# A change to a kernel

A Trainium2 kernel in raw Bass. Each change is traced through the code before it is run; then its result is given, and at the end why.

## The inputs

From the reference program:

~~~python
kernel_name = 'mk_gnn_ffn_d2_gnn_r8_2027c5'
~~~

The reference program's inputs, by name, type and shape:

~~~text
x: float32 [1250, 512]
src: int32 [41250]
dst: int32 [41250]
L0_gnn_wc: float32 [512, 512]
L0_gnn_wn: float32 [512, 512]
L0_gnn_bias: float32 [512]
L0_ffn_ln_g: float32 [512]
L0_ffn_ln_b: float32 [512]
L0_ffn_Wq: float32 [512, 512]
L0_ffn_Wk: float32 [512, 512]
L0_ffn_Wv: float32 [512, 512]
L0_ffn_Wo: float32 [512, 512]
L0_ffn_qn_g: float32 [64]
L0_ffn_kn_g: float32 [64]
L0_ffn_gate_W: float32 [512, 8]
L0_ffn_gate_b: float32 [8]
L0_ffn_W1: float32 [8, 512, 256]
L0_ffn_b1: float32 [8, 256]
L0_ffn_W2: float32 [8, 256, 512]
L0_ffn_b2: float32 [8, 512]
L1_gnn_W_self: float32 [512, 512]
L1_gnn_W_neigh: float32 [512, 512]
L1_gnn_bias: float32 [512]
L1_gnn_gamma: float32 [512]
L1_gnn_beta: float32 [512]
L1_ffn_pos_w: float32 [512, 1, 3]
L1_ffn_pos_b: float32 [512]
L1_ffn_qkv_w: float32 [1536, 512]
L1_ffn_qkv_b: float32 [1536]
L1_ffn_wo_w: float32 [512, 512]
L1_ffn_wo_b: float32 [512]
~~~

## The kernel

This version passes the check below. Parts that the changes do not touch are left out, as marked.

~~~python
from contextlib import ExitStack
import concourse.bass as bass
from concourse import mybir
F32 = mybir.dt.float32
F16 = mybir.dt.float16
F32R = mybir.dt.float32r
I32 = mybir.dt.int32
ALU = mybir.AluOpType
ACT = mybir.ActivationFunctionType
AX_X = mybir.AxisListType.X
P = 128
N = 1250
NT = (N + P - 1) // P
NP = NT * P
TAIL = N - (NT - 1) * P
D = 512
KD = D // P
H = 8
DH = D // H
HP = H // 2
NE = 41250
ET = (NE + P - 1) // P
EG = (ET + P - 1) // P
# ... lines 24 to 35 stand in the diff
FF = 256
FB = EX * FF // P
# ... lines 38 to 43 left out
BANK = 512
def pieces(n, most=BANK):
    return [(a, min(most, n - a)) for a in range(0, n, most)]
class Stage:
# ... lines 48 to 50 left out
    def signals(self, names):
        made = [self.nc.alloc_semaphore(name=f"{self.name}_{n}") for n in names.split()]
        if self.m.finished:
            self.nc.clear_and_free_semaphores(self.m.finished)
        self.m.finished = []
        self.ctx.callback(lambda: self.m.finished.extend(made))
        return made
    def sb(self, name, shape, dt=F32):
        return self.ctx.enter_context(self.nc.sbuf_tensor(f"{self.name}_{name}", shape, dt))
    def psum(self, name, shape):
        return self.ctx.enter_context(self.nc.psum_tensor(f"{self.name}_{name}", shape, F32))
def window(t):
    return min(max((t * SLOPE >> 6) - REACH, 0), N - WIN)
def graph_in(nc, m, io, space, wc, own, hi, lo, ahead):
    NC = -(-N // CD)
    CW = CD * NT
    XR, XT = 3, 2
# ... lines 68 to 75 left out
    def whole(c):
        return [j for j in range(NT) if c == min((min((j + 1) * P, N) - 1) // CD, NC - 1)]
# ... lines 78 to 92 stand in the diff
        used.append(counted)
# ... lines 94 to 102 stand in the diff
        part = space("part", 72704, [P, 2, EG, P], I32)
        key = space("key", 75776, [P, 4, EG, P])
        ends = space("ends", 81920, [P, 3, EG * P])
        hot_b = space("hot_b", 86528, [P, HOTS, P], F16)
# ... lines 107 to 109 left out
        base = space("base", 97024, [P, EG])
        worst = space("worst", 97056, [P, 3])
        flag = space("flag", 97088, [1, 2])
        flag_i = space("flag_i", 97120, [1, 1], I32)
        st = space("st", 97152, [P, 5, NT])
        xt = space("xt", 97408, [P, XT, KD, P])
# ... lines 116 to 118 left out
        ps_s = s.psum("ps_s", [P, 2, BANK])
# ... lines 120 to 148 left out
        def _(pool):
# ... lines 150 to 162 left out
            pool.affine_select(out=m.causal[:, :], in_=m.causal[:, :], compare_op=ALU.is_ge, fill=MASKED,
# ... lines 164 to 174 stand in the diff
            dve.memset(raw[:, 1, :, :], N - 1).then_inc(s_blank, 1)
            dve.memset(m.X[:, NT - 1, :], 0.0).then_inc(s_zeroed, 1)
# ... lines 177 to 211 left out
            dve.tensor_copy(ends[:, 0:2, :].rearrange("p n e -> p (n e)"), ps_f[:, 0:2 * EG * P]).then_inc(s_cols, 1)
            dve.wait_ge(s_cols, 1)
# ... lines 214 to 220 stand in the diff
                dve.wait_ge(s_var, NT + 1)
                dve.reciprocal(m.scale[:, :], st[:, 3, :]).then_inc(s_inv, 1)
# ... lines 223 to 240 left out
            with dve.Else():
                for t in range(ET):
                    if t == INVERT_AT:
# ... lines 244 to 250 stand in the diff
                if j:
                    pe.wait_ge(s_kept, j)
# ... lines 253 to 256 left out
            def open_side(kind, n):
                v = side[kind, n]
                if v >= 2:
                    pe.wait_ge(s_side_kept, v - 1)
                return ps_s[:, v % 2, :]
            def turn_rows(t):
                bank = open_side("cols", t)
                pe.wait_ge(s_rows, t + 1)
# ... lines 265 to 283 stand in the diff
                for g in range(EG):
# ... lines 285 to 323 left out
            with pe.Else():
                for t in range(ET):
                    beside(t)
                    for c, lo_d, hi_d in spans(t):
                        if opens[c] == t:
                            if c >= CHUNKS:
# ... lines 330 to 335 stand in the diff
                                       hot_m[:, t % HOTS, (lo_d - window(t)) * NT:(hi_d - window(t)) * NT],
# ... lines 337 to 345 left out
        def _(act):
# ... lines 347 to 386 left out
            def keep_own(t):
                v = side["own", t]
                act.wait_ge(s_side, v + 1)
                act.copy(own[:, t, :], ps_s[:, v % 2, :]).then_inc(s_side_kept, 1)
# ... lines 391 to 394 left out
            for t in range(ET):
# ... lines 396 to 402 left out
                if t in rows_at:
# ... lines 404 to 411 stand in the diff
                        act.copy(m.AT[:, :, c * CD:(c + 1) * CD],
                                 ps_c[:, c % CHUNKS, 0:CW].rearrange("p (d a) -> p a d", a=NT)).then_inc(s_drained, 1)
                for c0, j in flips_at.get(t, ()):
                    keep_flip(j)
SEQ = [9, 0, 8, 1, 7, 2, 6, 3, 5, 4]
# ... lines 417 to 419 left out
def causal_layer(nc, m, io, space, wqkv, gains, QO, KT, V, ahead):
    TN = H * NT
# ... lines 422 to 424 left out
    groups, before = [], [0]
# ... lines 426 to 445 left out
        s_fetched = (s_fetched_0, s_fetched_1)
# ... lines 447 to 450 left out
        ex = [space("ex_big", 61440, [P, 2, NP]), space("ex_small", 61440 + 10240, [P, 2, NP // 2])]
        pt = [space("pt_big", 61440 + 15360, [P, 2, NP]), space("pt_small", 61440 + 25600, [P, 2, NP // 2])]
        qs = space("qs", 92160, [P, 2, NP], F32R)
        kh = space("kh", 102400, [P, 2, NP], F32R)
        kl = space("kl", 112640, [P, 2, NP], F32R)
        qh = space("qh", 122880, [P, NP], F32R)
        ss = space("ss", 146816, [P, 3, 2, H])
        negm = space("negm", 147072, [P, TN])
        rsum = space("rsum", 147392, [P, TN])
        inv = space("inv", 147712, [P, TN])
        banks = s.psum("banks", [P, 8, BANK])
# ... lines 462 to 468 left out
        def logits(n):
            return (banks[:, 3:5, :] if n % 2 else banks[:, 0:3, :]).rearrange("p b c -> p (b c)")
# ... lines 471 to 632 left out
            def normed(t):
                if t >= 2:
                    act.wait_ge(s_turned_x, t - 1)
                act.activation(hn[:, t % 2, :], m.X[:, t, :], ACT.Identity, bias=m.shift[:, t:t + 1],
                               scale=m.scale[:, t:t + 1]).then_inc(s_rows, 1)
# ... lines 638 to 642 left out
            def keep_qk(t, n):
                act.wait_ge(s_qk_turned, 2 * t + n + 1)
                act.activation((KT if n else QO)[:, :, t * P:(t + 1) * P], ps_r(n), ACT.Copy,
                               scale=gains[:, 2 * KD + n:2 * KD + n + 1]).then_inc(s_qk_kept, 1)
            def root(t):
                act.wait_ge(s_summed, 2 * t + 2)
                if t:
                    act.wait_ge(s_inv, t)
                act.activation(ss[:, 1, :, :], ss[:, 0, :, :], ACT.Sqrt, bias=m.eps[:, 1:2]).then_inc(s_root, 1)
            def keep_v(t):
                act.wait_ge(s_v_ps, t + 1)
                act.copy(V[:, t, :], ps_v).then_inc(s_v_kept, 1)
# ... lines 655 to 781 left out
def experts(nc, m, io, space, QO, wo, gw, gb, b1, b2, s_early, early_done, w1, w2, AT, at_kept, ahead):
# ... lines 783 to 807 left out
    with ExitStack() as ctx:
# ... lines 809 to 923 left out
            def keep_own(G, f):
                if G >= 2:
                    act.wait_ge(s_h_ps, h_use["w1", G - 2, EX - 1, 1] + 1)
                keep(G, h_use["own", G, f], yt[:, G % 2, f, :])
# ... lines 928 to 956 left out
        def _(dve):
# ... lines 958 to 993 left out
            for G in range(NG):
# ... lines 995 to 1001 left out
                        gates(G + 1)
# ... lines 1003 to 1046 stand in the diff
        QO = space("tl_QO", 0, [P, KD, NP])
# ... lines 1048 to 1073 stand in the diff
        def place(n):
            return n // (2 * NT), n // NT % 2, n % NT
        def logits(n):
            return banks[:, 3 * (n % 2):3 * (n % 2) + 3, :].rearrange("p b c -> p (b c)")
        def proj_bank(t):
            return banks[:, t % 6, :]
# ... lines 1080 to 1085 stand in the diff
            for i in range(HP):
                for half in range(2):
# ... lines 1088 to 1094 stand in the diff
                                         ).then_inc(s_fetched[half], 16)
# ... lines 1096 to 1107 left out
        def _(pool):
# ... lines 1109 to 1118 stand in the diff
                    op = pool.tensor_tensor(kl[:, half, :], kl[:, half, :].bitcast(F32),
                                            kh[:, half, :].bitcast(F32), ALU.subtract)
                elif step == 2:
                    op = pool.tensor_copy(qh[lower, :], qs[lower, half, :].bitcast(F32))
                elif step == 3:
                    op = pool.tensor_tensor(qs[lower, half, :], qs[lower, half, :].bitcast(F32),
                                            qh[lower, :].bitcast(F32), ALU.subtract)
# ... lines 1126 to 1132 stand in the diff
                pool.wait_ge(s_negm, n + 1)
            def subtract(n):
# ... lines 1135 to 1139 left out
            def normalise(j):
                i, half, t = place(2 * j)
                r = slice(half * DH, (half + 1) * DH)
                pool.wait_ge(s_drained, 2 * j + 2)
                pool.wait_ge(s_kept, NG * (2 * j + 2))
# ... lines 1145 to 1155 stand in the diff
                if 0 <= n - 1 < TN:
                    subtract(n - 1)
                if n >= 5 and n % 2:
                    normalise((n - 5) // 2)
                hi, step = (n + 8) // NT, (n + 8) % NT
                if 0 < hi < 2 * HP and step < 5:
                    stage(hi, step)
                if n - 2 in work_at and work_at[n - 2][0] == "out":
                    t = work_at[n - 2][1]
                    pool.wait_ge(s_job_kept, kept_after[n - 2])
                    pool.tensor_tensor(m.X[:, t, :], m.X[:, t, :], partial[:, t, :], ALU.add).then_inc(s_added, 1)
                    pool.wait_ge(s_added, t + 1)
                if n < NT:
                    pool.tensor_tensor(m.X[:, n, :], m.X[:, n, :], m.wo_b[:, :], ALU.add).then_inc(s_biased, 1)
# ... lines 1170 to 1187 stand in the diff
                mm.then_inc(s_x_turned, 1)
            def project_qk(bank, i, name, c, k):
                a, w = cuts[c]
                f = i + (KD if name == "k" else 0)
                return pe.matmul(bank[:, 0:w], wt[:, k, f * P:(f + 1) * P], ct[:, k, a:a + w],
                                 start=(k == 0), stop=(k == KD - 1))
            def project_v(bank, i, ts):
                for t in ts:
                    to = bank[:, (t - ts[0]) * P:(t - ts[0] + 1) * P]
                    for k in range(KD):
                        pe.matmul(to, ct[:, k, t * P:(t + 1) * P], wt[:, k, 2 * D + i * P:2 * D + (i + 1) * P],
# ... lines 1199 to 1237 stand in the diff
                pe.wait_ge(s_inv, j + 1)
# ... lines 1239 to 1242 left out
                return mm
# ... lines 1244 to 1251 stand in the diff
                for b in range(w // P):
                    mm = pe.transpose(ps_t[:, b * P:(b + 1) * P], ex[:, n % EXS, a + b * P:a + (b + 1) * P],
# ... lines 1254 to 1304 left out
            def project(t):
# ... lines 1306 to 1314 left out
                                   stop=(k == KD - 1))
# ... lines 1316 to 1321 stand in the diff
                if 0 <= back < TN:
# ... lines 1323 to 1352 left out
        def _(act):
            def normed(t):
# ... lines 1355 to 1368 stand in the diff
                for k in range(KD):
                    act.activation(ct[:, k, a:a + w], z[:, k, a + 1:a + w + 1], ACT.Identity, scale=taps[:, k, 1:2],
                                   bias=taps[:, k, 3:4]).then_inc(s_mid, 1)
            def keep_qk(bank, i, name, c, done):
                a, w = cuts[c]
                if name == "q":
                    act.activation(QO[:, i, a:a + w], bank[:, 0:w], ACT.Identity, scale=scale, bias=qb[:, i:i + 1]
                                   ).then_inc(done, 1)
                else:
                    act.activation(KT[:, i % 2, a:a + w], bank[:, 0:w], ACT.Identity, bias=qb[:, KD + i:KD + i + 1]
                                   ).then_inc(done, 1)
            def keep_v(bank, i, ts):
                act.copy(V[:, i % 2, ts[0]:ts[-1] + 1, :],
                         bank[:, 0:len(ts) * P].rearrange("p (t c) -> p t c", c=P)).then_inc(s_job_kept, 1)
            def keep_job(n):
# ... lines 1384 to 1395 left out
                elif kind == "out":
                    act.copy(partial[:, i, :], ps_o).then_inc(s_job_kept, 1)
                else:
# ... lines 1399 to 1423 stand in the diff
                if n >= EXS:
# ... lines 1425 to 1458 left out
            for n in range(TN + 4):
# ... lines 1460 to 1474 left out
                if 0 <= back < TN:
# ... lines 1476 to 1492 stand in the diff
                            dve.wait_ge(s_mid, KD * c + k + 1)
                        else:
                            dve.wait_ge(s_conv, 2 * KD * c + k + 1)
# ... lines 1496 to 1518 stand in the diff
                dve.wait_ge(s_max, n + 1)
# ... lines 1520 to 1543 left out
def graph_out(nc, m, space, hi, lo, own, wn, s_wn, wn_done, spill):
    CUTS = pieces(NP)
    with ExitStack() as ctx:
# ... lines 1547 to 1551 left out
        inv = space("inv0", 104000, [P, NT])
# ... lines 1553 to 1616 left out
        def _(dve):
# ... lines 1618 to 1663 left out
            scales(1)
# ... lines 1665 to 1680 stand in the diff
        agg = space("agg1", 61440, [P, KD, NP])
# ... lines 1682 to 1689 stand in the diff
        sc = space("sc1", 98656, [P, 2, NT])
        inv = space("inv1", 98752, [P, NT])
        tmp = space("tmp1", 98816, [P, NT])
        ps_a = s.psum("ps_a", [P, KD, BANK])
        ps_t = s.psum("ps_t", [P, 2, KD, P])
# ... lines 1695 to 1714 left out
        def _(pe):
            def turn_rows(t):
                pe.wait_ge(s_rows, t + 1)
                if t >= 2:
                    pe.wait_ge(s_cols, t - 1)
                for k in range(KD):
                    mm = pe.transpose(ps_t[:, t % 2, k, :], xn[:, t % XR, k * P:(k + 1) * P], m.identf[:, :])
                mm.then_inc(s_turned, 1)
            def turn_weight(w):
                raw, _out, b = weights[w]
                if w >= KD:
                    pe.wait_ge(s_w_kept, w - KD + 1)
                for k in range(KD):
                    mm = pe.transpose(ps_a[:, w % KD, k * P:(k + 1) * P], raw[:, b, k * P:(k + 1) * P], m.identf[:, :])
                mm.then_inc(s_w_turned, 1)
# ... lines 1730 to 1768 left out
            for t in range(NT):
                if t + 1 < NT:
                    turn_rows(t + 1)
# ... lines 1772 to 1777 stand in the diff
                near(t)
# ... lines 1779 to 1784 stand in the diff
                if t >= XR:
# ... lines 1786 to 1791 left out
            def keep_own(t):
                act.wait_ge(s_own, t + 1)
                act.copy(own[:, t, :], ps_n[:, t % 2, :]).then_inc(s_own_kept, 1)
# ... lines 1795 to 1799 left out
            def root(t):
                act.wait_ge(s_aggr, t + 1)
                act.activation(sc[:, 0, t:t + 1], mv[:, t, 1:2], ACT.Sqrt, bias=m.eps[:, 0:1]).then_inc(s_root, 1)
# ... lines 1803 to 1816 left out
            keep(1)
# ... lines 1818 to 1829 stand in the diff
            def keep_weight(w):
                _raw, out, b = weights[w]
                dve.wait_ge(s_w_turned, w + 1)
                dve.tensor_copy(out[:, :, b * P:(b + 1) * P], ps_a[:, w % KD, :].rearrange("p (k c) -> p k c", k=KD)
                                ).then_inc(s_w_kept, 1)
            def low(t):
                dve.wait_ge(s_high, t + 1)
                dve.tensor_tensor(lo[:, t, :], xn[:, t % XR, :], hi[:, t, :], ALU.subtract).then_inc(s_low_v, 1)
# ... lines 1838 to 1921 left out
class Memory:
    def __init__(self, nc, ctx):
        def sb(name, shape, dt=F32):
            return ctx.enter_context(nc.sbuf_tensor(name, shape, dt))
        self.stages = 0
        self.finished = []
        self.X = sb("X", [P, NT, D])
        self.identf = sb("identf", [P, P])
        self.ident16 = sb("ident16", [P, P], F16)
        self.ruler = sb("ruler", [P, RULER], F16)
# ... lines 1932 to 1936 left out
        self.mv = sb("mv", [P, NT, 2])
        self.scale = sb("scale", [P, NT])
        self.shift = sb("shift", [P, NT])
# ... lines 1940 to 1943 left out
def build(nc, io, out):
    with ExitStack() as whole, nc.allow_non_contiguous_dma(reason="vectors of a few hundred elements"):
        m = Memory(nc, whole)
        floor = TOP - nc.sbuf_bytes_remaining
        def space(name, at, shape, dt=F32):
            return nc.alloc_sbuf_tensor_at(name, shape, dt, offset=floor + at)
# ... lines 1950 to 1970 left out
        QO = space("QO", 0, [P, KD, NP])
        KT = space("KT", 20480, [P, KD, NP])
        V = space("V", 40960, [P, NT, D])
        wo = space("wo0", 128000, [P, KD, D])
# ... lines 1975 to 1981 left out
        raw_ws = space("raw_ws", 53248, [P, KD, D])
        raw_wn = space("raw_wn", 90112, [P, KD, D])
        with ExitStack() as ctx:
            g1_in = ctx.enter_context(nc.semaphore("g1_in"))
            f1_in = ctx.enter_context(nc.semaphore("f1_in"))
# ... lines 1987 to 1994 left out
            experts(nc, m, io, space, QO, wo, gw, gb, b1, b2, w1_in, 16 * len(early), w1, w2, AT, at_kept,
# ... lines 1996 to 2012 stand in the diff
        "L1_gnn_gamma", "L1_gnn_beta", "L1_ffn_pos_w", "L1_ffn_pos_b", "L1_ffn_qkv_w", "L1_ffn_qkv_b",
# ... lines 2014 to 2019 left out
    arrays, io = {}, {}
# ... lines 2021 to 2023 left out
        io[name] = nc.dram_tensor(f"in_{name}", a.shape, mybir.dt.from_np(a.dtype), kind="ExternalInput").ap()
# ... lines 2025 to 2028 left out
~~~

## The check

Each version is built for the chip and then run in the instruction-level simulator with its race detector on. The run must end, and the outputs must be finite and agree with the reference within bounds. A version can fail by a data race, a semaphore race, a deadlock, NaN or inf, wrong values, a read of memory that it has not written, or a refusal by the build. The simulator fills memory that was never written with NaN and refuses most reads of bytes that still belong to an earlier tile.

## Change 1, to the kernel above

~~~diff
--- before.py
+++ after.py
@@ -24,12 +24,13 @@
 HOTS = 8
 CD = 51
 CHUNKS = 3
-WIN = 32
+WIN = 24
 SLOPE = 248
-REACH = 14
+REACH = 10
 LATER = 3
 RULER = 512
-INVERT_AT = 70
+INVERT_AT = 46
+LOW_AFTER = 12
 AWAY = 1 << 20
 TOP = 229344
 EX = 8
@@ -78,15 +79,15 @@
     flips_at = {}
     for c in range(NC):
         flips_at.setdefault(min(closes[c] + LATER, ET - 1), []).extend((c, j) for j in whole(c))
-    rows_at = {72 + 20 * t: t for t in range(NT)}
-    cols_at = {76 + 20 * t: t for t in range(NT)}
-    own_at = {82 + 20 * t: t for t in range(NT)}
-    side, order = {}, []
+    rows_at = {56 + 25 * t: t for t in range(NT)}
+    cols_at = {60 + 25 * t: t for t in range(NT)}
+    own_at = {65 + 25 * t + 5 * k: (t, k) for t in range(NT) for k in range(KD)}
+    side = {}
     for t in range(ET):
         for kind, at in (("cols", cols_at), ("own", own_at)):
-            if t in at:
-                side[kind, at[t]] = len(order)
-                order.append((kind, at[t]))
+            if t in at and (kind, at[t][0] if kind == "own" else at[t]) not in side:
+                side[kind, at[t][0] if kind == "own" else at[t]] = len(side)
+    by_pool = [t for t in range(HOTS, ET) if t % HOTS and t % 5 in (1, 3)]
     used, counted = [], 1
     for t in range(ET):
         counted += closes[spans(t)[-1][0]] != t
@@ -94,9 +95,9 @@
     with ExitStack() as ctx:
         s = Stage(nc, m, ctx, "gi")
         (s_made, s_zeroed, s_blank, s_edges, s_nodes, s_small, s_wc, s_base, s_split, s_flag, s_keyed, s_cols,
-         s_lined, s_flagged, s_onehot, s_used, s_closed, s_drained, s_flipped, s_kept, s_shift, s_mean, s_var, s_inv,
+         s_lined, s_flagged, s_onehot, s_half_hot, s_used, s_closed, s_drained, s_flipped, s_kept, s_shift, s_mean, s_var, s_inv,
          s_scaled, s_rows, s_high, s_low, s_side, s_side_kept) = s.signals(
-            "made zeroed blank edges nodes small wc base split flag keyed cols lined flagged onehot used closed "
+            "made zeroed blank edges nodes small wc base split flag keyed cols lined flagged onehot half_hot used closed "
             "drained flipped kept shift mean var inv scaled rows high low side side_kept")
         ruler_i = space("ruler_i", 67584, [P, RULER], I32)
         raw = space("raw", 69632, [P, 2, EG, P], I32)
@@ -164,11 +165,26 @@
                                base=0, pattern=[[-1, P]], channel_multiplier=1).then_inc(s_made, 1)
             pool.affine_select(out=m.padded[:, NT - 1:NT], in_=m.padded[:, NT - 1:NT], compare_op=ALU.is_ge,
                                fill=1.0, base=TAIL - 1, pattern=[[0, 1]], channel_multiplier=-1).then_inc(s_made, 1)
-            pool.wait_ge(s_inv, 1)
-            pool.tensor_tensor(m.shift[:, :], st[:, 1, :], m.scale[:, :], ALU.mult).then_inc(s_scaled, 1)
-            for t in range(NT):
+            def half_hot(t):
+                pool.wait_ge(s_used, used[t - HOTS])
+                if by_pool.index(t):
+                    pool.wait_ge(s_half_hot, by_pool.index(t))
+                pool.tensor_scalar(hot_b[:, t % HOTS, :], m.ruler[:, 0:P], ends[:, 0, t:t + 1], None, ALU.is_equal
+                                   ).then_inc(s_half_hot, 1)
+            def shifts():
+                pool.wait_ge(s_inv, 1)
+                pool.tensor_tensor(m.shift[:, :], st[:, 1, :], m.scale[:, :], ALU.mult).then_inc(s_scaled, 1)
+            def low(t):
                 pool.wait_ge(s_high, t + 1)
                 pool.tensor_tensor(lo[:, t, :], xn[:, t % XR, :], hi[:, t, :], ALU.subtract).then_inc(s_low, 1)
+            pool.wait_ge(s_cols, 1)
+            for t in range(ET):
+                if t in by_pool:
+                    half_hot(t)
+                if t == INVERT_AT + HOTS:
+                    shifts()
+                if t - LOW_AFTER in rows_at:
+                    low(rows_at[t - LOW_AFTER])
         @block.vector
         def _(dve):
             dve.memset(raw[:, 0, :, :], AWAY).then_inc(s_blank, 1)
@@ -214,7 +230,8 @@
             dve.wait_ge(s_flagged, 1)
             dve.wait_ge(s_base, 6)
             def one_hot(u, b_of, m_of, width):
-                dve.tensor_scalar(hot_b[:, u, :], m.ruler[:, 0:P], b_of, None, ALU.is_equal)
+                if b_of is not None:
+                    dve.tensor_scalar(hot_b[:, u, :], m.ruler[:, 0:P], b_of, None, ALU.is_equal)
                 dve.tensor_scalar(hot_m[:, u, 0:width], m.ruler[:, 0:width], m_of, None, ALU.is_equal
                                   ).then_inc(s_onehot, 1)
             def invert():
@@ -244,7 +261,7 @@
                         invert()
                     if t >= HOTS:
                         dve.wait_ge(s_used, used[t - HOTS])
-                    one_hot(t % HOTS, ends[:, 0, t:t + 1], ends[:, 1, t:t + 1], WIN * NT)
+                    one_hot(t % HOTS, None if t in by_pool else ends[:, 0, t:t + 1], ends[:, 1, t:t + 1], WIN * NT)
         @block.tensor
         def _(pe):
             def flip(j):
@@ -265,19 +282,21 @@
                 for k in range(KD):
                     mm = pe.transpose(bank[:, k * P:(k + 1) * P], xn[:, t % XR, k * P:(k + 1) * P], m.identf[:, :])
                 mm.then_inc(s_side, 1)
-            def own_rows(t):
-                bank = open_side("own", t)
-                if t == 0:
-                    pe.wait_ge(s_wc, 16)
-                pe.wait_ge(s_side_kept, side["cols", t] + 1)
-                for k in range(KD):
-                    mm = pe.matmul(bank[:, :], xt[:, t % XT, k, :], wc[:, k, :], start=(k == 0), stop=(k == KD - 1))
-                mm.then_inc(s_side, 1)
+            def own_rows(t, k):
+                bank = ps_s[:, side["own", t] % 2, :]
+                if k == 0:
+                    open_side("own", t)
+                    if t == 0:
+                        pe.wait_ge(s_wc, 16)
+                    pe.wait_ge(s_side_kept, side["cols", t] + 1)
+                mm = pe.matmul(bank[:, :], xt[:, t % XT, k, :], wc[:, k, :], start=(k == 0), stop=(k == KD - 1))
+                if k == KD - 1:
+                    mm.then_inc(s_side, 1)
             def beside(t):
                 if t in cols_at:
                     turn_rows(cols_at[t])
                 if t in own_at:
-                    own_rows(own_at[t])
+                    own_rows(*own_at[t])
             pe.wait_ge(s_made, 3)
             pe.wait_ge(s_split, 5)
             for n in range(2):
@@ -330,6 +349,8 @@
                                 pe.wait_ge(s_drained, c - CHUNKS + 1)
                             pe.matmul(ps_c[:, c % CHUNKS, 0:CW], none[:, :], m.ruler[:, 0:CW], start=True, stop=False)
                     pe.wait_ge(s_onehot, t + 1)
+                    if t in by_pool:
+                        pe.wait_ge(s_half_hot, by_pool.index(t) + 1)
                     for c, lo_d, hi_d in spans(t):
                         mm = pe.matmul(ps_c[:, c % CHUNKS, (lo_d - c * CD) * NT:(hi_d - c * CD) * NT],
                                        hot_b[:, t % HOTS, :],
@@ -404,8 +425,8 @@
                     normed(rows_at[t])
                 if t in cols_at:
                     keep_cols(cols_at[t])
-                if t in own_at:
-                    keep_own(own_at[t])
+                if t in own_at and own_at[t][1] == KD - 1:
+                    keep_own(own_at[t][0])
                 for c in range(NC):
                     if closes[c] == t:
                         act.wait_ge(s_closed, c + 1)
@@ -1003,44 +1024,52 @@
                 dve.wait_ge(s_x_free, x_use[EX - 1, tiles(G)[-1]] + 1)
                 for t in tiles(G):
                     dve.bn_stats(m.stats[:, t, :], m.X[:, t, :])
-def top_layer(nc, m, io, space, raw_qk, raw_v, taps, qb, s_ahead, ahead_done, out):
+def top_layer(nc, m, io, space, wt, taps, qb, out):
     TN = H * NT
     LEFT, EXS, TOPS, PTS = 2, 3, 4, 4
+    ALONE = 3
+    BY_ACT, BY_DVE = (0, 2, 4), (0, 2, 4)
     groups = pieces(NP)
     NG = len(groups)
     cuts = pieces(NP)
     scale = float(D) ** -0.5
     v_groups = [range(0, 4), range(4, 8), range(8, NT)]
-    turns = [0, KD, 2 * KD, 1, KD + 1, 2 * KD + 1, 2, KD + 2, 2 * KD + 2, 3, KD + 3, 2 * KD + 3]
+    first_qk = [("k", 0), ("q", 0), ("k", 1), ("k", 2), ("q", 1), ("q", 2)]
     qk_jobs = [[("q", 0)], [("k", 0)], [("q", 1)], [("k", 1)], [("q", 2), ("k", 2)]]
     work_at, kept_after, jobs_before = {}, {}, {}
+    qk_done = [None]
+    for v, ts in enumerate(v_groups):
+        work_at[1 + v] = ("v", 0, ts)
     for i in range(1, HP):
-        for v, job in enumerate(qk_jobs):
-            work_at[2 * NT * (i - 1) + 1 + 2 * v] = ("qk", i, job)
-        for v, ts in enumerate(v_groups):
-            work_at[2 * NT * (i - 1) + 11 + 2 * v] = ("v", i, ts)
+        at = 2 * NT * (i - 1) + (5 if i == 1 else 1)
+        for job in qk_jobs:
+            work_at[at] = ("qk", i, job)
+            at += 2
+        qk_done.append(at - 2)
+        for ts in v_groups:
+            work_at[at] = ("v", i, ts)
+            at += 2
     EARLY = 8
     for b in range(KD):
         work_at[57 + 2 * b] = ("wo", b, None)
     for t in range(EARLY):
         work_at[65 + 2 * t] = ("out", t, None)
-    evictions, jobs = len(v_groups), len(v_groups)
+    evictions, jobs = 0, 0
     for n in range(TN + 4):
         kept_after[n - 1], jobs_before[n] = evictions, jobs
         if n in work_at:
             jobs += 1
             evictions += len(work_at[n][2]) if work_at[n][0] == "qk" else 1
-    qk_kept = [None] + [kept_after[2 * NT * (i - 1) + 1 + 2 * (len(qk_jobs) - 1)] for i in range(1, HP)]
-    v_kept = [len(v_groups)] + [kept_after[2 * NT * (i - 1) + 11 + 2 * (len(v_groups) - 1)] for i in range(1, HP)]
+    qk_kept = [None] + [kept_after[n] for n in qk_done[1:]]
     qkv_jobs = jobs_before[57]
     with ExitStack() as ctx:
         s = Stage(nc, m, ctx, "tl")
-        (s_zn, s_w_turned, s_w_kept, s_x_turned, s_x_kept, s_edge, s_tapped, s_mid, s_conv, s_first, s_first_kept,
-         s_job, s_job_kept, s_wo_in, s_added, s_staged_k,
+        (s_zn_a, s_zn_p, s_x_turned, s_x_kept_a, s_x_kept_v, s_edge, s_tapped, s_mid, s_conv, s_first, s_first_kept,
+         s_job, s_job_kept, s_wo_in, s_added,
          s_fetched_0, s_fetched_1, s_staged, s_scored, s_max, s_negm, s_read, s_max2, s_topped, s_exp, s_rest,
          s_sum, s_inv, s_blank, s_probs, s_turned, s_kept, s_weighed, s_drained, s_normed, s_biased,
          s_projected, s_final, s_stored) = s.signals(
-            "zn w_turned w_kept x_turned x_kept edge tapped mid conv first first_kept job job_kept wo_in added staged_k "
+            "zn_a zn_p x_turned x_kept_a x_kept_v edge tapped mid conv first first_kept job job_kept wo_in added "
             "fetched_0 fetched_1 staged scored max negm read max2 topped exp rest sum inv blank probs turned kept "
             "weighed drained normed biased projected final stored")
         s_fetched = (s_fetched_0, s_fetched_1)
@@ -1048,26 +1077,25 @@
         KT = space("tl_KT", 20480, [P, 2, NP])
         V = space("tl_V", 30720, [P, 2, NT, P])
         ct = space("tl_ct", 40960, [P, KD, NP])
-        wt = space("tl_wt", 61440, [P, KD, 3 * D])
+        wo = space("tl_wo", 102400, [P, KD, D])
+        z = space("tl_z", 61440, [P, KD, NP + 2])
+        zn = space("tl_zn", 82944, [P, 3, D])
+        kh = space("tl_kh", 61440, [P, 2, NP], F32R)
+        kl = space("tl_kl", 71680, [P, 2, NP], F32R)
+        qs = space("tl_qs", 81920, [P, 2, NP], F32R)
+        qh = space("tl_qh", 92160, [P, NP], F32R)
+        spread_to = space("tl_spread", 97280, [P, 2, 2 * P])
+        ot = space("tl_ot", 99328, [P, 2, 2 * P])
+        ex = space("tl_ex", 126976, [P, EXS, NP])
+        left = space("tl_left", 142336, [P, LEFT, N])
+        pt = space("tl_pt", 152352, [P, PTS, NP])
+        m8 = space("tl_m8", 173312, [P, TOPS, 16])
+        e16 = space("tl_e16", 173568, [P, 2, 16])
+        negm = space("tl_negm", 173696, [P, TN])
+        rsum = space("tl_rsum", 174016, [P, TN])
+        inv = space("tl_inv", 174336, [P, TN])
         raw_wo = (m.bias0, m.bias1, m.gamma1, m.beta1)
         partial = space("tl_partial", 40960, [P, EARLY, D])
-        wo = space("tl_wo", 61440, [P, KD, D])
-        z = space("tl_z", 96256, [P, KD, NP + 2])
-        zn = space("tl_zn", 86016, [P, 3, D])
-        qs = space("tl_qs", 86016, [P, 2, NP], F32R)
-        kh = space("tl_kh", 96256, [P, 2, NP], F32R)
-        kl = space("tl_kl", 106496, [P, 2, NP], F32R)
-        qh = space("tl_qh", 116736, [P, NP], F32R)
-        ex = space("tl_ex", 121856, [P, EXS, NP])
-        left = space("tl_left", 137216, [P, LEFT, N])
-        pt = space("tl_pt", 147232, [P, PTS, NP])
-        spread_to = space("tl_spread", 167712, [P, 2, 2 * P])
-        ot = space("tl_ot", 169760, [P, 2, 2 * P])
-        m8 = space("tl_m8", 171808, [P, TOPS, 16])
-        e16 = space("tl_e16", 172064, [P, 2, 16])
-        negm = space("tl_negm", 172192, [P, TN])
-        rsum = space("tl_rsum", 172512, [P, TN])
-        inv = space("tl_inv", 172832, [P, TN])
         banks = s.psum("banks", [P, 8, BANK])
         ps_t, ps_o = banks[:, 6, :], banks[:, 7, :]
         block = ctx.enter_context(nc.Block())
@@ -1080,6 +1108,12 @@
         def chunk_tiles(c):
             a, w = cuts[c]
             return min((a + w) // P + 1, NT)
+        def wait_kept(engine, rows):
+            by_dve = sum(1 for t in BY_DVE if t < rows)
+            if by_dve:
+                engine.wait_ge(s_x_kept_v, by_dve)
+            if rows > by_dve:
+                engine.wait_ge(s_x_kept_a, rows - by_dve)
         @block.sync
         def _(sp):
             sp.wait_ge(s_first_kept, 6)
@@ -1088,7 +1122,7 @@
                     r = slice(half * DH, (half + 1) * DH)
                     if i:
                         sp.wait_ge(s_job_kept, qk_kept[i])
-                        sp.wait_ge(s_scored, (2 * i + half - 1) * NT)
+                        sp.wait_ge(s_scored, 2 * (2 * i + half - 1) * NT)
                     for arrived, rows in ((kl, KT[r, i % 2:i % 2 + 1, :]), (qs, QO[r, i:i + 1, :])):
                         for to in range(2):
                             sp.dma_start(arrived[to * DH:(to + 1) * DH, half:half + 1, :].bitcast(F32), rows
@@ -1109,10 +1143,10 @@
             upper, lower = slice(0, DH), slice(DH, P)
             def stage(hi, step):
                 half = hi % 2
-                if step == (2 if hi == 0 else 0):
+                if step == 0:
                     pool.wait_ge(s_fetched[half], 64 * (hi // 2) + 64)
                     if hi >= 2:
-                        pool.wait_ge(s_scored, (hi - 1) * NT)
+                        pool.wait_ge(s_scored, 2 * (hi - 1) * NT)
                 if step == 0:
                     op = pool.tensor_copy(kh[:, half, :], kl[:, half, :].bitcast(F32))
                 elif step == 1:
@@ -1126,7 +1160,7 @@
                 else:
                     op = pool.tensor_copy(qs[upper, half, :], qs[upper, half, :].bitcast(F32))
                 op.then_inc(s_staged, 1)
-                pool.wait_ge(s_staged, 5 * hi + step - 1)
+                pool.wait_ge(s_staged, 5 * (hi - 1) + step + 1)
             def negate(n):
                 pool.wait_ge(s_max, n + 1)
                 pool.tensor_scalar(negm[:, n:n + 1], m8[:, n % TOPS, 0:1], -1.0, None, ALU.mult).then_inc(s_negm, 1)
@@ -1145,11 +1179,14 @@
                 pool.tensor_tensor(QO[r, i, t * P:(t + 2) * P], ot[r, j % 2, :], spread_to[r, j % 2, :], ALU.mult
                                    ).then_inc(s_normed, 1)
                 pool.wait_ge(s_normed, j + 1)
-            pool.wait_ge(s_w_kept, 3 * KD)
+            for t in range(NT):
+                if t not in BY_ACT:
+                    if t >= 3:
+                        pool.wait_ge(s_x_turned, t - 2)
+                    pool.tensor_scalar(zn[:, t % 3, :], m.X[:, t, :], m.scale[:, t:t + 1], m.shift[:, t:t + 1],
+                                       ALU.mult, ALU.add).then_inc(s_zn_p, 1)
             pool.memset(ex[:, :, N:NP], 0.0).then_inc(s_blank, 1)
             pool.wait_ge(s_blank, 1)
-            for step in (2, 3, 4):
-                stage(0, step)
             for n in range(TN + 4):
                 if n < TN:
                     negate(n)
@@ -1170,18 +1207,13 @@
                     pool.wait_ge(s_biased, n + 1)
         @block.tensor
         def _(pe):
-            def turn_weight(v):
-                b = turns[v]
-                raw = raw_v[:, b - 2 * KD, :] if b >= 2 * KD else raw_qk[:, b, :]
-                if v >= 2:
-                    pe.wait_ge(s_w_kept, v - 1)
-                for k in range(KD):
-                    mm = pe.transpose(banks[:, v % 2, k * P:(k + 1) * P], raw[:, k * P:(k + 1) * P], m.identf[:, :])
-                mm.then_inc(s_w_turned, 1)
             def turn_rows(t):
-                pe.wait_ge(s_zn, t + 1)
+                if t in BY_ACT:
+                    pe.wait_ge(s_zn_a, BY_ACT.index(t) + 1)
+                else:
+                    pe.wait_ge(s_zn_p, t + 1 - sum(1 for a in BY_ACT if a < t))
                 if t >= 2:
-                    pe.wait_ge(s_x_kept, t - 1)
+                    wait_kept(pe, t - 1)
                 for k in range(KD):
                     mm = pe.transpose(banks[:, 2 + t % 2, k * P:(k + 1) * P], zn[:, t % 3, k * P:(k + 1) * P],
                                       m.identf[:, :])
@@ -1199,39 +1231,50 @@
                                   start=(k == 0), stop=False)
                     mm = pe.matmul(to, m.ones[0:1, :], m.v_b[0:1, i * P:(i + 1) * P], start=False, stop=True)
                 return mm
-            pe.wait_ge(s_ahead, ahead_done)
-            for v in range(3 * KD):
-                turn_weight(v)
-                if 0 <= v - 1 < NT:
-                    turn_rows(v - 1)
-            pe.wait_ge(s_w_kept, 3 * KD)
-            u = 0
-            for job in qk_jobs:
-                for name, c in job:
-                    pe.wait_ge(s_conv, 2 * KD * (c + 1))
-                    if u >= 2:
-                        pe.wait_ge(s_first_kept, u - 1)
-                    for k in range(KD):
-                        mm = project_qk(banks[:, 4 + u % 2, :], 0, name, c, k)
-                    mm.then_inc(s_first, 1)
-                    u += 1
-            for v, ts in enumerate(v_groups):
-                if v >= 2:
-                    pe.wait_ge(s_job_kept, v - 1)
-                project_v(banks[:, 7 - v % 2, :], 0, ts).then_inc(s_job, 1)
+            def first(u):
+                name, c = first_qk[u]
+                pe.wait_ge(s_conv, 2 * KD * (c + 1))
+                if u >= 2:
+                    pe.wait_ge(s_first_kept, u - 1)
+                for k in range(KD):
+                    mm = project_qk(banks[:, 4 + u % 2, :], 0, name, c, k)
+                mm.then_inc(s_first, 1)
+            for t in range(NT - 1):
+                turn_rows(t)
+            first(0)
+            turn_rows(NT - 1)
+            for u in range(1, 4):
+                first(u)
             def scores(n):
                 i, half, t = place(n)
                 if n == 0:
-                    pe.wait_ge(s_staged_k, 2)
-                pe.wait_ge(s_staged, 5 * (n // NT) + 3)
+                    pe.wait_ge(s_first_kept, 4)
+                elif n == 1:
+                    pe.wait_ge(s_first_kept, len(first_qk))
+                elif n == ALONE:
+                    pe.wait_ge(s_fetched[0], 64)
+                elif n >= NT:
+                    pe.wait_ge(s_staged, 5 * (n // NT))
                 if n >= 2:
                     pe.wait_ge(s_exp, n - 1)
                     pe.wait_ge(s_read, n - 1)
-                for part in (kh, kl):
-                    for a, w in pieces(N):
-                        mm = pe.matmul(logits(n)[:, a:a + w], qs[:, half, t * P:(t + 1) * P],
-                                       part[:, half, a:a + w], start=(part is kh), stop=(part is kl))
-                mm.then_inc(s_scored, 1)
+                if n < NT:
+                    for at, (a, w) in zip((0, 1, 0), pieces(N)):
+                        r = slice(at * DH, (at + 1) * DH)
+                        if at and n >= ALONE:
+                            q, k = qs[r, 0, :].bitcast(F32), kl[r, 0, :].bitcast(F32)
+                        else:
+                            q, k = QO[0:DH, 0, :], KT[0:DH, 0, :]
+                        mm = pe.matmul(logits(n)[:, a:a + w], q[:, t * P:(t + 1) * P], k[:, a:a + w],
+                                       start=True, stop=True)
+                        if a:
+                            mm.then_inc(s_scored, 1)
+                else:
+                    for part in (kh, kl):
+                        for a, w in pieces(N):
+                            mm = pe.matmul(logits(n)[:, a:a + w], qs[:, half, t * P:(t + 1) * P],
+                                           part[:, half, a:a + w], start=(part is kh), stop=(part is kl))
+                    mm.then_inc(s_scored, 2)
             def spread(j):
                 i, half, t = place(2 * j)
                 r = slice(half * DH, (half + 1) * DH)
@@ -1244,8 +1287,6 @@
             def turn(n, g):
                 if g == 0:
                     pe.wait_ge(s_probs, n + 1)
-                    if n == 0:
-                        pe.wait_ge(s_job_kept, len(v_groups))
                 if NG * n + g:
                     pe.wait_ge(s_kept, NG * n + g)
                 a, w = groups[g]
@@ -1316,6 +1357,8 @@
                 mm.then_inc(s_projected, 1)
             pe.wait_ge(s_blank, 1)
             scores(0)
+            first(4)
+            first(5)
             for n in range(TN + 3):
                 back = n - 2
                 even = n >= 4 and n % 2 == 0
@@ -1355,14 +1398,14 @@
                 if t >= 3:
                     act.wait_ge(s_x_turned, t - 2)
                 act.activation(zn[:, t % 3, :], m.X[:, t, :], ACT.Identity, bias=m.shift[:, t:t + 1],
-                               scale=m.scale[:, t:t + 1]).then_inc(s_zn, 1)
+                               scale=m.scale[:, t:t + 1]).then_inc(s_zn_a, 1)
             def keep_rows(t):
                 act.wait_ge(s_x_turned, t + 1)
                 act.copy(z[:, :, t * P + 1:(t + 1) * P + 1],
-                         banks[:, 2 + t % 2, :].rearrange("p (k c) -> p k c", k=KD)).then_inc(s_x_kept, 1)
+                         banks[:, 2 + t % 2, :].rearrange("p (k c) -> p k c", k=KD)).then_inc(s_x_kept_a, 1)
             def middle(c):
                 a, w = cuts[c]
-                act.wait_ge(s_x_kept, chunk_tiles(c))
+                wait_kept(act, chunk_tiles(c))
                 act.wait_ge(s_tapped, 1)
                 if c == len(cuts) - 1:
                     act.wait_ge(s_edge, 2)
@@ -1399,25 +1442,18 @@
                     act.wait_ge(s_job, qkv_jobs)
                     act.copy(wo[:, :, i * P:(i + 1) * P], ps_o.rearrange("p (k c) -> p k c", k=KD)
                              ).then_inc(s_job_kept, 1)
-            normed(0)
-            normed(1)
-            for t in range(NT):
-                if t + 2 < NT:
-                    normed(t + 2)
-                keep_rows(t)
-                for c in range(len(cuts)):
-                    if t == chunk_tiles(c) - 1 and c < len(cuts) - 1:
-                        middle(c)
-            middle(len(cuts) - 1)
-            u = 0
-            for job in qk_jobs:
-                for name, c in job:
-                    act.wait_ge(s_first, u + 1)
-                    keep_qk(banks[:, 4 + u % 2, :], 0, name, c, s_first_kept)
-                    u += 1
-            for v, ts in enumerate(v_groups):
-                act.wait_ge(s_job, v + 1)
-                keep_v(banks[:, 7 - v % 2, :], 0, ts)
+            for t in BY_ACT:
+                normed(t)
+                if t and t - 1 not in BY_DVE:
+                    keep_rows(t - 1)
+            for c in range(len(cuts)):
+                for t in range(BY_ACT[-1] + 1, NT):
+                    if (chunk_tiles(c - 1) if c else 0) <= t < chunk_tiles(c):
+                        keep_rows(t)
+                middle(c)
+            for u, (name, c) in enumerate(first_qk):
+                act.wait_ge(s_first, u + 1)
+                keep_qk(banks[:, 4 + u % 2, :], 0, name, c, s_first_kept)
             def exponentials(n):
                 act.wait_ge(s_read, n + 1)
                 act.wait_ge(s_negm, n + 1)
@@ -1476,17 +1512,17 @@
                     keep(back, 2)
         @block.vector
         def _(dve):
-            def keep_weight(v):
-                dve.wait_ge(s_w_turned, v + 1)
-                dve.tensor_copy(wt[:, :, turns[v] * P:(turns[v] + 1) * P],
-                                banks[:, v % 2, :].rearrange("p (k c) -> p k c", k=KD)).then_inc(s_w_kept, 1)
+            def keep_rows(t):
+                dve.wait_ge(s_x_turned, t + 1)
+                dve.tensor_copy(z[:, :, t * P + 1:(t + 1) * P + 1],
+                                banks[:, 2 + t % 2, :].rearrange("p (k c) -> p k c", k=KD)).then_inc(s_x_kept_v, 1)
             def sides(c):
                 a, w = cuts[c]
                 if c == len(cuts) - 1:
-                    dve.wait_ge(s_x_kept, NT)
+                    wait_kept(dve, NT)
                     dve.memset(z[:, :, N + 1:NP + 2], 0.0).then_inc(s_edge, 1)
                     dve.wait_ge(s_edge, 2)
-                dve.wait_ge(s_x_kept, chunk_tiles(c))
+                wait_kept(dve, chunk_tiles(c))
                 for v, tap in enumerate((0, 2)):
                     for k in range(KD):
                         if v == 0:
@@ -1496,23 +1532,17 @@
                         dve.scalar_tensor_tensor(out=ct[:, k, a:a + w], in0=z[:, k, a + tap:a + tap + w],
                                                  scalar=taps[:, k, tap:tap + 1], in1=ct[:, k, a:a + w],
                                                  op0=ALU.mult, op1=ALU.add).then_inc(s_conv, 1)
-            dve.wait_ge(s_ahead, ahead_done)
             dve.memset(z[:, :, 0:1], 0.0).then_inc(s_edge, 1)
             dve.tensor_scalar(qb[:, 0:KD], qb[:, 0:KD], scale, None, ALU.mult)
             dve.tensor_scalar(taps[:, :, 1:2], taps[:, :, 1:2], 1.0, None, ALU.add).then_inc(s_tapped, 1)
-            for v in range(3 * KD):
-                keep_weight(v)
+            for t in BY_DVE:
+                keep_rows(t)
             dve.wait_ge(s_edge, 1)
             for c in range(len(cuts)):
                 sides(c)
-            dve.wait_ge(s_fetched[0], 64)
-            dve.tensor_copy(kh[:, 0, :], kl[:, 0, :].bitcast(F32)).then_inc(s_staged_k, 1)
-            dve.wait_ge(s_staged_k, 1)
-            dve.tensor_tensor(kl[:, 0, :], kl[:, 0, :].bitcast(F32), kh[:, 0, :].bitcast(F32), ALU.subtract
-                              ).then_inc(s_staged_k, 1)
             def largest(n):
                 lf = left[:, n % LEFT, :]
-                dve.wait_ge(s_scored, n + 1)
+                dve.wait_ge(s_scored, 2 * n + 2)
                 if n >= TOPS:
                     dve.wait_ge(s_sum, n - TOPS + 1)
                 dve.max(m8[:, n % TOPS, 0:8], logits(n)[:, 0:N]).then_inc(s_max, 1)
@@ -1665,16 +1695,16 @@
             for t in range(8, NT):
                 add(t)
             scales(2)
-def graph_last(nc, m, space, raw_ws, raw_wn, s_weights, weights_done, ahead):
+def graph_last(nc, m, space, raw_ws, raw_wn, s_weights, weights_done, ahead, raw_next, next_w):
     CUTS = pieces(NP)
     XR, XT = 3, 2
     with ExitStack() as ctx:
         s = Stage(nc, m, ctx, "gz")
         (s_rows, s_high, s_low_v, s_low_p, s_turned, s_cols, s_own, s_own_kept, s_summed, s_kept_v, s_kept_a, s_near,
          s_added, s_biased, s_inv, s_seen, s_aggr, s_root, s_step, s_done, s_seen2, s_aggr2, s_root2, s_step2, s_mv,
-         s_dev, s_scaled, s_w_turned, s_w_kept) = s.signals(
+         s_dev, s_scaled, s_w_turned, s_w_kept, s_next_turned, s_next_kept) = s.signals(
             "rows high low_v low_p turned cols own own_kept summed kept_v kept_a near added biased inv seen aggr "
-            "root step done seen2 aggr2 root2 step2 mv dev scaled w_turned w_kept")
+            "root step done seen2 aggr2 root2 step2 mv dev scaled w_turned w_kept next_turned next_kept")
         hi = space("hi1", 0, [P, NT, D], F16)
         lo = space("lo1", 10240, [P, NT, D], F16)
         own = space("own1", 20480, [P, NT, D])
@@ -1682,8 +1712,8 @@
         xn = space("xn1", 81920, [P, XR, D])
         xt = space("xt1", 40960, [P, XT, KD, P])
         h = space("h1", 45056, [P, 3, D])
-        ws = space("ws", 144384, [P, KD, D])
-        wn = space("wn1", 152576, [P, KD, D])
+        ws = space("ws", 152576, [P, KD, D])
+        wn = space("wn1", 160768, [P, KD, D])
         weights = [(raw_ws, ws, b) for b in range(KD)] + [(raw_wn, wn, b) for b in range(KD)]
         st = space("st1", 98304, [P, NT, 6])
         mv = space("mv1", 98560, [P, NT, 2])
@@ -1772,6 +1802,15 @@
                 own_rows(t)
                 if t < KD:
                     turn_weight(KD + t)
+            def turn_next(v):
+                if v == 0:
+                    pe.wait_ge(ahead[0], 16 * len(ahead[1]))
+                    pe.wait_ge(s_cols, NT)
+                if v >= 2:
+                    pe.wait_ge(s_next_kept, v - 1)
+                for k in range(KD):
+                    mm = pe.transpose(ps_t[:, v % 2, k, :], raw_next[:, v, k * P:(k + 1) * P], m.identf[:, :])
+                mm.then_inc(s_next_turned, 1)
             gather(0)
             gather(1)
             for t in range(0, 4):
@@ -1779,6 +1818,10 @@
             gather(2)
             for t in range(4, NT):
                 near(t)
+                if t < NT - 1:
+                    turn_next(t - 4)
+            for v in range(NT - 5, 3 * KD):
+                turn_next(v)
         @block.scalar
         def _(act):
             def normed(t):
@@ -1818,12 +1861,21 @@
             for t in range(0, 4):
                 root(t)
             keep(2)
+            def keep_next(v):
+                act.wait_ge(s_next_turned, v + 1)
+                act.copy(next_w[:, :, v * P:(v + 1) * P], ps_t[:, v % 2, :, :]).then_inc(s_next_kept, 1)
             for t in range(4, 8):
                 root(t)
+                if t < 7:
+                    keep_next(t - 4)
             roots(0)
             roots(1)
-            for t in range(8, NT):
-                root(t)
+            root(8)
+            for v in range(3, 8):
+                keep_next(v)
+            root(9)
+            for v in range(8, 3 * KD):
+                keep_next(v)
             roots(2)
         @block.vector
         def _(dve):
@@ -1996,17 +2048,17 @@
                     (g1_in, [(raw_ws[:, :, :], rows_of(io["L1_gnn_W_self"])),
                              (raw_wn[:, :, :], rows_of(io["L1_gnn_W_neigh"]))]))
             m.AT = AT
-            raw_qk = space("raw_qk", 128000, [P, 2 * KD, D])
-            raw_v = space("raw_v", 160768, [P, KD, D])
+            raw_qkv = space("raw_qkv", 128000, [P, 3 * KD, D])
+            wt = space("wt", 102400, [P, KD, 3 * D])
             taps = space("taps", 173184, [P, KD, 4])
             qb = space("qb", 173248, [P, 2 * KD])
             qkv_rows = rows_of(io["L1_ffn_qkv_w"])
             fetch = [(taps[:, :, 0:3], io["L1_ffn_pos_w"].rearrange("(k p) a c -> p k (a c)", p=P)),
                      (taps[:, :, 3:4], io["L1_ffn_pos_b"].rearrange("(k p a) -> p k a", p=P, a=1)),
                      (qb[:, :], io["L1_ffn_qkv_b"][0:2 * D].rearrange("(k p) -> p k", p=P)),
-                     (raw_qk[:, :, :], qkv_rows[:, 0:2 * KD, :]), (raw_v[:, :, :], qkv_rows[:, 2 * KD:3 * KD, :])]
-            graph_last(nc, m, space, raw_ws, raw_wn, g1_in, 32, (f1_in, fetch))
-            top_layer(nc, m, io, space, raw_qk, raw_v, taps, qb, f1_in, 16 * len(fetch), out)
+                     (raw_qkv[:, :, :], qkv_rows[:, 0:3 * KD, :])]
+            graph_last(nc, m, space, raw_ws, raw_wn, g1_in, 32, (f1_in, fetch), raw_qkv, wt)
+            top_layer(nc, m, io, space, wt, taps, qb, out)
 _INS = ["x", "src", "dst", "L0_gnn_wc", "L0_gnn_wn", "L0_gnn_bias", "L0_ffn_ln_g", "L0_ffn_ln_b", "L0_ffn_Wq",
         "L0_ffn_Wk", "L0_ffn_Wv", "L0_ffn_Wo", "L0_ffn_qn_g", "L0_ffn_kn_g", "L0_ffn_gate_W", "L0_ffn_gate_b",
         "L0_ffn_W1", "L0_ffn_b1", "L0_ffn_W2", "L0_ffn_b2", "L1_gnn_W_self", "L1_gnn_W_neigh", "L1_gnn_bias",
~~~

### Trace

1. Hunks in order.
 - Constants: `WIN` 24, `REACH` 10, `INVERT_AT` 46, `LOW_AFTER` 12.
 - graph_in: `rows_at`, `cols_at`, `own_at` respaced, own split by k; `by_pool` and `s_half_hot` added; Pool writes some `hot_b` slots; `shifts` and `low` move into Pool's tile loop; PE waits on `s_half_hot`.
 - top_layer: weight turning removed, V of pair 0 becomes `work_at` jobs, space map moved, zn and kept rows split over engines, head 0 scored in plain fp32, `s_scored` counts two per tile.
 - graph_last: `ws`, `wn1` moved; `turn_next`/`keep_next` fill `wt`.
 - build: `raw_qkv`, `wt`, four fetches.

2. Window. A tile advances `248/64 = 3.875` nodes, N/ET = 3.87. A 24-wide window with 10 behind leaves about 9 nodes ahead after the tile's own 5. Some 100 edges of deviation at the middle is about 3 nodes. A miss would set the flag and take the other branch. Not a fault on likely input.

3. `hot_b` on two engines. Can Pool overwrite a slot in use? `half_hot(t)` waits `s_used >= used[t - HOTS]`, as DVE does. The last chunk of a span closes only at the last tile, so used[t] = t + 2; t = 8 waits 2, t = 11 waits 5. PE reads slot t after `s_onehot >= t+1` and, for Pool tiles, `s_half_hot >= index+1`. DVE reusing a Pool slot waits on PE, which waited on Pool. `ends` is complete because `s_used` implies DVE's setup was passed. Ordered.

4. Side work. `own_at` for t = 0 is 65, 70, 75, 80; the next cols is 85; the last own is 65 + 225 + 15 = 305 < 323. `side` gives cols 0, own 1, cols 2, so the open group sits in bank 1 while bank 0 is turned. `s_side` rises only at k = 3. Pool reaches `shifts` at t = 54, after DVE's invert at 46; Act's `normed(0)` is at 56. `low(0)` at 68 needs only Act's work from 56. No cycle.

5. graph_last. `raw_qkv` is 128000 to 152576, `ws` to 160768, `wn1` to 168960, taps at 173184; no overlap. `wt` is 102400 to 126976, above `tmp1`. Its writer is Act after `s_next_turned`, issued after `gather(2)` on PE; the Trainium skill's tensor page says MATMULs complete in program order, so anything gather reads there is finished. `ps_t` is guarded by `pe.wait_ge(s_cols, NT)`. `turn_next(2)` needs kept 1 = `keep_next(0)`, after `root(4)`, which needs near(4): issued earlier. `turn_next(4)` needs `keep_next(2)` after `root(6)`: near(6) is earlier. `turn_next(5)` comes after near(9). This closes.

6. top_layer space. z 61440 to 81952, zn 82944 to 89088, kh/kl/qs/qh 61440 to 97280. First writers of kl and qs are DMAs after `s_first_kept >= 6`, behind all `s_conv`. ex ends at 142336, left 152336, pt 172832, qb 173280, m8 at 173312. No live overlap. The end grows by about 1.4 KiB; the floor cannot be formed.

7. Row splitting. PE row 3 waits `s_zn_p >= 2` (rows 1, 3) and kept rows 0 and 1 (one each). Act keeps 1, 3, then after `middle(0)` 5 to 8, then 9; `middle(0)` needs rows 0 to 4: DVE 3, Act 2. Closed. Banks: scores(0) takes 0 to 2 while `first(4)`, `first(5)` use 4 and 5; scores(1) on 3 to 5 waits for six kept.

8. Head 0 scores. Increments fall at a = 512 and a = 1024: two per tile, and `largest` waits 2n + 2. Piece 0 shares the row group of piece 1024 and is earlier in PE order. For n >= 3 the middle piece reads the fetched upper copy after `s_fetched[0] >= 64`. `normalise` overwrites only QO columns of tiles already scored. V jobs at 1, 2, 3 fall before the first `even` trip at 4. Sound, as far as printed.

9. Pair 1 timing. `at = 5` for i = 1, so the five qk jobs are at 5, 7, 9, 11, 13 and `qk_done[1] = 13`. Before, the last was 1 + 8 = 9. For i = 2 the last is 29, as before. The sync queue for i = 1 does `sp.wait_ge(s_job_kept, qk_kept[i])` with kept_after[13], so it needs job 13 evicted by Act.

10. Who needs that fetch? Pool: `hi, step = (n + 8) // NT, (n + 8) % NT`; n = 12 gives hi = 2, step 0. `stage(2, 0)` waits `s_fetched[0] >= 64 * 1 + 64 = 128`, that is, the four i = 1 DMAs. Pool stands at n = 12 until Act has done job 13. The old margin was three trips (9 against 12), and i = 2 keeps it (29 against 32); here it is minus one.

11. Can Act reach job 13 with Pool stopped at n = 12? Pool has done `negate(12)` and `subtract(11)`, so `s_negm` is 13. PE's scores(14) needs `s_exp >= 13`, which is exponentials(12): possible. `exponentials(13)` has `act.wait_ge(s_negm, n + 1)` = 14, which only `negate(13)` gives, in Pool's trip 13, behind the blocked stage. If Act's trip 13 puts `exponentials(13)` before `keep_job(13)`, the ring is Pool → DMA → Act job 13 → `s_negm` 14 → Pool. The order inside Act's trip is in lines left out; only `keep(back, 2)` is seen at its end. If the job is kept ahead of the exponentials, the ring opens.

12. Other positions of the same ring: PE's job 13 itself does not need `negate(13)`, except through `s_kept` should Act's `keep(11, g)` stand behind `exponentials(13)`. The deleted `v_kept` has no printed reader; `kept_after` of trip 3 already counts the three V evictions.

13. Weighing: memory, banks and counts close. The one unclosed place is the wait at Pool n = 12 for a job of trip 13. If exponentials naturally stand early in an Act trip, as the scores two tiles on depend on them, the likelier forecast is a hang. Should it run, the riskiest new access is Act's write of `wt`, closed by `s_next_turned` behind gather(2).

Verdict before the run: it deadlocks (chance of passing: 42 in 100).

### Result

The version deadlocked.

~~~text
DeadlockException: Deadlock detected!
simulate(): machine quiescent with 9 timeline(s) still parked — deadlock:
  Core 0: SP waits for ACT, ACT waits for PL, PL waits for SP.
  The program has branches, so an instruction said to be still to come may never run.
  Core 0: SP is stuck at I-10284 (EventSemaphore, just before kernel.py:1128): tl6_job_kept (Sem144) is 7 and must be >= 9. ACT I-14882 (Activation, kernel.py:1418) would add 1, but comes 8 instructions after I-14870, where ACT is stuck; 34 more instructions would add to it.
  Core 0: ACT is stuck at I-14870 (EventSemaphore, just before kernel.py:1462): tl6_negm (Sem155) is 13 and must be >= 14. PL I-10499 (TensorScalarPtr, kernel.py:1166) would add 1, but comes 3 instructions after I-10495, where PL is stuck; 66 more instructions would add to it.
  Core 0: PL is stuck at I-10495 (EventSemaphore, just before kernel.py:1151): tl6_fetched_0 (Sem150) is 64 and must be >= 128. SP I-10285 (DMACopy, kernel.py:1128) would add 16, but comes 1 instruction after I-10284, where SP is stuck; 11 more instructions would add to it.
  Core 0: PE is stuck at I-11790 (EventSemaphore, just before kernel.py:1294): tl6_probs (Sem164) is 12 and must be >= 13. PL I-10503 (TensorTensor, kernel.py:1171) would add 1, but comes 5 instructions after I-10495, where PL is stuck; 67 more instruction
~~~

## Trying a fix

Steps 10 and 11 found this ring. SP holds `s_job_kept` 7 against 9, ACT `s_negm` 13 against 14, and Pool `s_fetched_0` 64 against 128. Pool's staging must start after `negate(13)`; starting it two trips later does that and keeps jobs on odd trips.

~~~diff
--- before.py
+++ after.py
@@ -1195,5 +1195,5 @@
                 if n >= 5 and n % 2:
                     normalise((n - 5) // 2)
-                hi, step = (n + 8) // NT, (n + 8) % NT
+                hi, step = (n + 6) // NT, (n + 6) % NT
                 if 0 < hi < 2 * HP and step < 5:
                     stage(hi, step)
~~~

`stage(2, 0)` moves to Pool's trip 14, after `negate(13)` and `negate(14)`, so Act can pass `exponentials(13)`, keep job 13 and release the fetch. Staging of each later head ends in trip `10 * hi - 2`; `scores(10 * hi)` already needs that trip's `negate` through `s_exp`, so no new ring is likely. The count `5 * (n // NT)` is unchanged. The remaining risk is a fault after tile 14 that the hang hid. Chance of passing: 80 in 100.

The patched version passed the check.

The pass confirms that moving `stage(2, 0)` from Pool's trip 12 to trip 14 breaks the ring, and that the check finds no later fault; of the chip it settles nothing. The patch cures the fault and leaves the rest of the change in place. The try says staging "must start after" `negate(13)`, but an earlier last job would likely do too. "Keeps jobs on odd trips" is false for one job: the change puts a V job on trip 2. All other entries of `work_at` are on odd trips, and the patch moves none of them. That `s_exp` counts one per tile rests on left-out lines.

## Why change 1 failed

The rule is from the code and the message: a wait blocks everything behind it on its queue. Before the change, pair 1's last qk job on trip 9 stood three trips ahead of `stage(2, 0)` at 12. The patched version has 13 against 14, which suffices. A chip would hang too, since the Trainium skill's page on debugging hangs names an unsatisfiable set of semaphore waits as a cause.

The trace in hindsight. The forecast was right. Steps 9 to 11 decided it, and their numbers match the message. Step 8's "reads the fetched upper copy" is loose wording: for `at` = 1 the slice is partitions 64 to 127, the higher-numbered half, which the code names `lower`. Step 4 is false in "the open group sits in bank 1 while bank 0 is turned": by its own numbers the group is open from tile 65 to tile 80, and bank 0 is turned at 60 and 85, so the two never coincide. Neither touches the finding.

Step 11 left the order inside Act's trip open, and step 13's "naturally stand early" was a guess; the message settles only that job 13 is evicted after `exponentials(13)`, with the `s_negm` wait 8 instructions ahead of the eviction. Step 12's doubt about `keep(11, g)` is not what holds Act. PE's stop on `s_probs` >= 13 is a consequence: its increment also lies behind Pool's stage. Step 2's flag branch rests on left-out lines.

To carry over. When jobs in a software-pipelined loop are moved to later trips, recompute for each consumer queue the trip at which it blocks on their result, and check that the producer can reach its trip without anything that consumer issues afterwards.
